# A change to a kernel

A Trainium2 kernel in Tile for eight cores. Each change is traced through the code before it is run; then its result is given, and at the end why.

## The inputs

From the reference program:

~~~python
kernel_name = 'mk_prb_d2_jaxref_r4_139f95'
~~~

The reference program's inputs, by name, type and shape, before any split over the cores:

~~~text
L0_attn_x: bfloat16 [4, 1024, 256]
L0_attn_W_qkv: bfloat16 [256, 768]
L0_attn_b_qkv: bfloat16 [768]
L0_attn_W_out: bfloat16 [256, 256]
L0_attn_b_out: bfloat16 [256]
L0_ffn_Wq: bfloat16 [256, 256]
L0_ffn_routers: bfloat16 [255, 256]
L0_ffn_leaf_keys: bfloat16 [256, 256]
L0_ffn_leaf_values: bfloat16 [256, 256]
L0_ffn_Wout_w: bfloat16 [256, 256]
L0_ffn_Wout_b: bfloat16 [256]
L1_attn_W_kqv: bfloat16 [256, 768]
L1_attn_b_kqv: bfloat16 [768]
L1_attn_W_o: bfloat16 [256, 256]
L1_attn_b_o: bfloat16 [256]
L1_ffn_router_w: bfloat16 [256, 8]
L1_ffn_gate_w: bfloat16 [8, 256, 256]
L1_ffn_up_w: bfloat16 [8, 256, 256]
L1_ffn_down_w: bfloat16 [8, 256, 256]
L1_ffn_shared_gate_w: bfloat16 [256, 512]
L1_ffn_shared_up_w: bfloat16 [256, 512]
L1_ffn_shared_down_w: bfloat16 [512, 256]
~~~

## The kernel

This version passes the check below.

~~~python
import ml_dtypes
import numpy as np
from concourse import mybir, bass
from concourse.libnrt import PhysicalAddress, get_dma_mask_from_physical, logical_to_physical_core_id
F32 = mybir.dt.float32
BF = mybir.dt.bfloat16
ACT = mybir.ActivationFunctionType
ALU = mybir.AluOpType
AX = mybir.AxisListType
POOL = mybir.EngineType.Pool
def input_shard_spec():
    return {"L0_attn_x": (("core_a", "core_b"), None, None)}
def _bf(a):
    return np.ascontiguousarray(a).astype(ml_dtypes.bfloat16)
def _phys(arm, rank):
    lg = arm.logical - arm.logical % 8 + rank
    return logical_to_physical_core_id(lg, arm.node_id_4, trn_type="TRN2")
def kernel(tc, ins, outs):
    nc = tc.nc
    out = outs[0]
    I = {k: v for k, v in ins.items()}
    par = nc.sync.partition_id() & 1
    kap = np.arange(128)
    mask_np = np.zeros((2, 128, 2, 128), np.float32)
    for p in range(2):
        for q in range(2):
            mask_np[p, :, q] = ((2 * kap + q)[:, None] <= (2 * kap + p)[None, :])
    sel_np = np.zeros((128, 4), np.float32)
    for r in range(4):
        sel_np[32 * r + 16, r] = 1.0
    pm_np = np.zeros((128, 2), np.float32)
    for m in range(2):
        pm_np[:, m] = ((kap // 16) % 2 == m)
    big = 2.0 ** 60
    LO, HI, NOK = 1e-31, 1e31, 8192
    ap_np = np.zeros((128, 16, 32), np.float32)
    bp_np = np.zeros((128, 16, 32), np.float32)
    ng_np = np.zeros((128, 4), np.float32)
    for t in range(128):
        ap_np[t, :, 16 + t % 8] = 1.0
        bp_np[t, :, 16:24] = -big
        bp_np[t, :, 16 + t % 8] = 0.0
    for r in range(4):
        for a in range(4):
            ng_np[32 * r + a, a] = -1.0
    s4_np = np.zeros((128, 32), np.float32)
    for p_ in range(128):
        s4_np[p_, 4 * (p_ // 16) + (p_ % 16) // 4] = 1.0
    m4_np = (kap[:, None] % 4 == np.arange(4)[None, :]).astype(np.float32)
    cons_np = np.concatenate([np.eye(128), s4_np, m4_np, ng_np, sel_np, pm_np, ap_np[:, 0, 16:32], bp_np[:, 0, 16:32]], 1)
    d_con = nc.inline_tensor(_bf(cons_np), "c_con")
    d_mask = nc.inline_tensor(_bf(mask_np), "c_mask")
    g0d = nc.dram_tensor("res0_again", [128, 4, 2, 2, 256], BF, kind="Internal")
    d_cT = nc.dram_tensor("cT_scratch", [2, 8, 256], BF, kind="Internal")
    from contextlib import ExitStack
    with ExitStack() as es:
        P = es.enter_context
        cp = P(tc.sbuf_pool(name="const", bufs=1))
        wk = P(tc.sbuf_pool(name="work", bufs=2))
        def ct(shape, dt, name):
            return cp.tile(shape, dt, name=name)
        con = ct([128, 206], BF, "con")
        nc.scalar.dma_start(out=con[:], in_=d_con[:, :])
        xt = ct([128, 4, 256], BF, "xt")
        gat = [ct([128, 4, 2, 2, 256], BF, f"gat{h}") for h in range(2)]
        for h in range(2):
            for b in range(4):
                (nc.vector if 4 * h + b >= 5 else nc.gpsimd).memset(gat[h][:, b], 0.0)
        xv = I["L0_attn_x"][:, :, :].rearrange("o (j i q) d -> q i (o j) d", q=2, i=128)
        for h in range(2):
            nc.sync.dma_start(out=xt[:, 2 * h:2 * h + 2], in_=xv[bass.ds(par, 1), :, 2 * h:2 * h + 2].rearrange("o i j d -> (o i) j d"))
        ident = con[:, 0:128]
        sel4 = con[:, 128:160]
        m4 = con[:, 160:164]
        negd = con[:, 164:168]
        sel = con[:, 168:172]
        pmb = con[:, 172:174]
        def load_w(name, cols, kb, eng):
            t = ct([128, kb, cols], BF, "w_" + name)
            eng.dma_start(out=t[:], in_=I[name][:, :].rearrange("(k p) c -> p k c", p=128))
            return t
        rout = ct([128, 2, 256], BF, "rout")
        nc.vector.memset(rout[:, 1, :], 0.0)
        nc.scalar.dma_start(out=rout[:, 0, :], in_=I["L0_ffn_routers"][0:128, :])
        nc.scalar.dma_start(out=rout[0:127, 1, :], in_=I["L0_ffn_routers"][128:255, :])
        Wq = load_w("L0_ffn_Wq", 256, 2, nc.scalar)
        Wqkv = load_w("L0_attn_W_qkv", 768, 2, nc.sync)
        bqkv = ct([1, 768], BF, "bqkv")
        nc.scalar.dma_start(out=bqkv[:], in_=I["L0_attn_b_qkv"][:].rearrange("(o n) -> o n", o=1))
        lval = load_w("L0_ffn_leaf_values", 256, 2, nc.sync)
        Wow = load_w("L0_ffn_Wout_w", 256, 2, nc.sync)
        WoutP = ct([128, 4, 256], BF, "WoutP")
        for c in range(2):
            nc.sync.dma_start(out=WoutP[64 * c:64 * c + 64], in_=I["L0_attn_W_out"][:, :].rearrange("(q p) c -> p q c", p=64))
        bo0 = ct([128, 256], BF, "bo0")
        nc.sync.dma_start(out=bo0[:], in_=I["L0_attn_b_out"][:].rearrange("(o n) -> o n", o=1).broadcast_to([128, 256]))
        bo1 = ct([128, 256], BF, "bo1")
        nc.sync.dma_start(out=bo1[:], in_=I["L0_ffn_Wout_b"][:].rearrange("(o n) -> o n", o=1).broadcast_to([128, 256]))
        Wkqv = load_w("L1_attn_W_kqv", 768, 2, nc.sync)
        bkqv = ct([128, 6], BF, "bkqv")
        nc.sync.dma_start(out=bkqv[:], in_=I["L1_attn_b_kqv"][:].rearrange("(m p) -> p m", p=128))
        bk, bv = bkqv[:, 0:2], bkqv[:, 4:6]
        mask = ct([128, 2, 128], BF, "mask")
        nc.sync.dma_start(out=mask[:], in_=d_mask[bass.ds(par, 1), :, :, :].rearrange("o p q c -> (o p) q c"))
        rw = load_w("L1_ffn_router_w", 8, 2, nc.sync)
        sgw = load_w("L1_ffn_shared_gate_w", 512, 2, nc.sync)
        suw = load_w("L1_ffn_shared_up_w", 512, 2, nc.sync)
        sdw = load_w("L1_ffn_shared_down_w", 256, 4, nc.sync)
        gw, uw, dw = [], [], []
        for e in range(8):
            for lst, nm in ((gw, "L1_ffn_gate_w"), (uw, "L1_ffn_up_w"), (dw, "L1_ffn_down_w")):
                t = ct([128, 2, 256], BF, f"{nm}_{e}")
                nc.sync.dma_start(out=t[:], in_=I[nm][e, :, :].rearrange("(k p) c -> p k c", p=128))
                lst.append(t)
        Wo = ct([128, 4, 256], BF, "Wo")
        wo_v = I["L1_attn_W_o"][:, :].rearrange("(m r v d) c -> r d m v c", m=2, r=4, v=2)
        bo = ct([1, 256], BF, "bo")
        nc.sync.dma_start(out=bo[:], in_=I["L1_attn_b_o"][:].rearrange("(o n) -> o n", o=1))
        WoN = load_w("L1_attn_W_o", 256, 2, nc.sync)
        halfneg = ct([128, 4], F32, "halfneg")
        nc.vector.memset(halfneg[:], -0.5)
        ones = ct([1, 128], BF, "ones")
        nc.vector.memset(ones[:], 1.0)
        zrow = ct([1, 512], BF, "zrow")
        nc.vector.memset(zrow[:], 0.0)
        An, Bn, Vn, mxp = [], [], [], []
        for i in range(2):
            for lst, nm, c0 in ((An, "An", 174), (Bn, "Bn", 190)):
                t = ct([128, 16, 32], BF, f"{nm}{i}")
                nc.vector.tensor_copy(t[:, :, 16:32], con[:, c0:c0 + 16].unsqueeze(1).broadcast_to([128, 16, 16]))
                lst.append(t)
            t = ct([128, 16, 32], BF, f"Vn{i}")
            nc.vector.memset(t[:], 0.0)
            nc.vector.memset(t[:, :, 16:17], 1.0)
            Vn.append(t)
            t = ct([128, 4, 32], BF, f"mx{i}")
            nc.vector.memset(t[:], 0.0)
            mxp.append(t)
        pm = ct([128, 2], F32, "pm")
        nc.vector.tensor_copy(pm[:], pmb)
        nc.vector.memset(Wo[:], 0.0)
        for r in range(4):
            for m in range(2):
                nc.sync.dma_start(out=Wo[32 * r:32 * r + 16, 2 * m:2 * m + 2, :], in_=wo_v[r, :, m])
        x1 = ct([128, 4, 256], F32, "x1")
        xnT = ct([128, 4, 2, 128], BF, "xnT")
        x1T = [ct([128, 2, 256], BF, f"x1T{h}") for h in range(2)]
        xall = [ct([128, 2, 2, 256], BF, f"xall{h}") for h in range(2)]
        KT = [ct([128, 2, 4, 128], BF, f"KT{h}") for h in range(2)]
        QE = [ct([128, 2, 2, 256], BF, f"QE{h}") for h in range(2)]
        V = [ct([128, 4, 16, 32], BF, f"V{h}") for h in range(2)]
        res = [ct([128, 2, 256], BF, f"res{h}") for h in range(2)]
        On = [ct([128, 4, 256], BF, f"Onh{h}") for h in range(2)]
        lall = ct([128, 2, 4, 8], F32, "lall")
        ci = ct([1, 16], mybir.dt.int32, "ci")
        flg = ct([1, 8, 16], mybir.dt.int32, "flg")
        nc.gpsimd.memset(flg[:], NOK)
        cc = P(tc.collective(replica_groups=[list(range(8))], sems=5,
                             shared_outs=[t[:] for t in xall] + [t[:] for t in gat] + [flg[:], g0d[:]]))
        def layernorm(src, dst, tiles, nm):
            n = len(tiles)
            st = wk.tile([128, n, 6], F32, name="st" + nm, tag="st")
            mv = wk.tile([128, n, 2], F32, name="mv" + nm, tag="mv")
            rs = wk.tile([128, n], F32, name="rs" + nm, tag="rs")
            ve = wk.tile([128, n], F32, name="ve" + nm, tag="ve")
            for a, j in enumerate(tiles):
                nc.vector.bn_stats(st[:, a, :], src[:, j, :])
                nc.vector.bn_aggr(mv[:, a, :], st[:, a, :])
            nc.vector.tensor_scalar(ve[:], mv[:, :, 1], 1e-5, None, ALU.add)
            nc.gpsimd.tensor_tensor(rs[:], ve[:], halfneg[:, 0:n], ALU.pow)
            for a, j in enumerate(tiles):
                nc.vector.tensor_scalar(dst[:, a, :], src[:, j, :], mv[:, a, 0:1], rs[:, a:a + 1],
                                        ALU.subtract, ALU.mult)
        psum = P(tc.psum_pool(name="psum", bufs=1))
        def s_unit():
            return psum.tile([128, 2, 512], F32, name="S", tag="S", bufs=2)
        def pt(shape, dt, name, tag):
            return psum.tile(shape, dt, name=name, tag=tag)
        alt = [0]
        def galt():
            alt[0] += 1
            return "GA" if alt[0] % 2 else "GB"
        def transposed(src, nm, tag):
            t = pt([128, 2, 256], BF, "tp" + nm, tag)
            for a in range(2):
                for b in range(2):
                    nc.tensor.transpose(t[:, b, a * 128:(a + 1) * 128], src[:, a, b * 128:(b + 1) * 128], ident)
            s = ct([128, 2, 256], BF, "T" + nm)
            nc.scalar.copy(s[:], t[:])
            return s
        def fold(lt, rhs, nm, tag):
            o = ct([128, 2, 256], BF, nm)
            gp = pt([128, 2, 256], F32, "f" + nm, tag)
            for a in range(2):
                for k in range(2):
                    nc.tensor.matmul(gp[:, a, :], lt[:, k, a * 128:(a + 1) * 128], rhs[:, k, :], start=(k == 0), stop=(k == 1))
            nc.scalar.copy(o[:], gp[:])
            return o
        wv = Wqkv[:].rearrange("p k (h c) -> p k h c", c=48)
        bv3 = bqkv[:].rearrange("o (h c) -> o h c", c=48)
        def l0_ln(H):
            xn = wk.tile([128, 2, 256], BF, name="xn", tag="xn")
            layernorm(xt, xn, [2 * H, 2 * H + 1], "a")
            return xn
        def l0_xt(H, a, xn, gt):
            j = 2 * H + a
            tp = pt([128, 2, 128], BF, "xtp", gt())
            for k in range(2):
                nc.tensor.transpose(tp[:, k, :], xn[:, a, k * 128:(k + 1) * 128], ident)
            nc.scalar.copy(xnT[:, j], tp[:])
        def l0_gate(H, a, gt, g):
            j = 2 * H + a
            zp = pt([128, 256], F32, "zp", gt())
            for k in range(2):
                nc.tensor.matmul(zp[:], xnT[:, j, k, :], FV["G"][:, k, :], start=(k == 0), stop=(k == 1))
            nc.scalar.activation(g[:, a], zp[:], ACT.Tanh, scale=0.5)
        def l0_qkv(H, a, gt):
            j = 2 * H + a
            XT = []
            for n3, dst in enumerate((An[a], Bn[a], Vn[a])):
                qp = pt([128, 16, 16], F32, "qp", gt())
                c0 = 16 * n3
                for k in range(2):
                    nc.tensor.matmul(qp[:], xnT[:, j, k, :], wv[:, k, :, c0:c0 + 16], start=(k == 0), stop=False)
                nc.tensor.matmul(qp[:], ones[:], bv3[:, :, c0:c0 + 16], start=False, stop=True)
                nc.scalar.copy(dst[:, :, 0:16], qp[:])
                T = wk.tile([128, 32, 16], BF, name=f"XT{n3}", tag=f"XT{n3}")
                nc.vector.transpose(T[:].rearrange("p t h -> p h t"), dst[:])
                XT.append(T[:].rearrange("p t h -> p (t h)"))
            return XT
        def l0_max(H, a, XT, gt):
            AT, BT, VT = XT
            mx = mxp[a]
            Vg = wk.tile([128, 4, 4, 32], BF, name="Vg", tag="Vg")
            for rp in range(2):
                S1 = s_unit()
                for tb in range(4):
                    for c in range(2):
                        cs = slice(128 * tb + 64 * c, 128 * tb + 64 * c + 64)
                        for q in range(2):
                            r = 2 * rp + q
                            nc.tensor.matmul(S1[64 * c:64 * c + 64, q, 64 * tb:64 * tb + 64], AT[32 * r:32 * r + 32, cs],
                                             BT[32 * r:32 * r + 32, cs], start=True, stop=True, tile_position=(32 * r, 64 * c))
                for tb in range(4):
                    for q in range(2):
                        r = 2 * rp + q
                        nc.tensor.matmul(S1[:, q, 256 + 32 * tb:288 + 32 * tb], VT[32 * r:32 * r + 32, 128 * tb:128 * tb + 128],
                                         ident[32 * r:32 * r + 32, 32 * r:32 * r + 32], start=True, stop=True, tile_position=(32 * r, 0))
                with nc.allow_low_precision("bf16 row max"):
                    nc.vector.tensor_reduce(mx[:, 2 * rp:2 * rp + 2, 0:4], S1[:, :, 0:256].rearrange("p r (b c) -> p r b c", c=64), AX.X, ALU.max)
                nc.scalar.copy(Vg[:, 2 * rp:2 * rp + 2], S1[:, :, 256:384].rearrange("p r (b c) -> p r b c", c=32))
            mtp = pt([128, 128], BF, "mtp", gt())
            nc.tensor.transpose(mtp[:], mx[:].rearrange("p r c -> p (r c)"), ident)
            mxT = wk.tile([128, 128], BF, name="mxT", tag="mxT")
            nc.vector.tensor_copy(mxT[:], mtp[:])
            return Vg, mxT
        def l0_exp(H, a, XT, mxT):
            AT, BT, VT = XT
            Pm = wk.tile([128, 4, 4, 128], BF, name="Pm", tag="Pm")
            for rp in range(2):
                S2 = s_unit()[:].rearrange("p r (b c) -> p r b c", c=128)
                for tb in range(4):
                    cs = slice(128 * tb, 128 * tb + 128)
                    for q in range(2):
                        r = 2 * rp + q
                        nc.tensor.matmul(S2[:, q, tb, :], BT[32 * r:32 * r + 32, cs], AT[32 * r:32 * r + 32, cs],
                                         start=True, stop=False, tile_position=(32 * r, 0))
                    for q in range(2):
                        r = 2 * rp + q
                        nc.tensor.matmul(S2[:, q, tb, :], negd[32 * r:32 * r + 32, tb:tb + 1].broadcast_to([32, 128]),
                                         mxT[32 * r:32 * r + 32, :], start=False, stop=True, tile_position=(32 * r, 0))
                nc.scalar.activation(Pm[:, 2 * rp:2 * rp + 2], S2, ACT.Exp, scale=0.25)
            return Pm
        def l0_tree(H, th):
            f = wk.tile([128, 2, 256, 2], F32, name="f", tag="f", bufs=1)
            nc.vector.tensor_scalar(f[:, :, :, 1], th[:], 0.5, 0.5, ALU.mult, ALU.add)
            nc.vector.tensor_scalar(f[:, :, :, 0], th[:], -0.5, 0.5, ALU.mult, ALU.add)
            def outer(nm, n, k, lo, hi, dt=F32):
                o = wk.tile([128, 2, n * k], dt, name=nm, tag=nm)
                nc.vector.tensor_tensor(o[:].rearrange("p a (n k) -> p a n k", k=k), lo.unsqueeze(3).broadcast_to([128, 2, n, k]), hi, ALU.mult)
                return o
            def lev(l):
                return f[:, :, (1 << l) - 1:(2 << l) - 1, :]
            def flat(l):
                return lev(l).rearrange("p a n b -> p a (n b)")
            P67 = outer("P67", 128, 2, flat(6), lev(7))
            P45 = outer("P45", 32, 2, flat(4), lev(5))
            P23 = outer("P23", 8, 2, flat(2), lev(3))
            P01 = outer("P01", 2, 2, flat(0), lev(1))
            P47 = outer("P47", 64, 4, P45[:], P67[:].rearrange("p a (n k) -> p a n k", k=4))
            P03 = outer("P03", 4, 4, P01[:], P23[:].rearrange("p a (n k) -> p a n k", k=4))
            return outer("lpb", 16, 16, P03[:], P47[:].rearrange("p a (n k) -> p a n k", k=16), BF)
        def l0_lpt(H, lpb, gt):
            lpT = wk.tile([128, 2, 2, 128], BF, name="lpT", tag="lpT")
            ltp = pt([128, 2, 2, 128], BF, "ltp", gt())
            for a in range(2):
                for k in range(2):
                    nc.tensor.transpose(ltp[:, a, k, :], lpb[:, a, k * 128:(k + 1) * 128], ident)
            nc.scalar.copy(lpT[:], ltp[:])
            return lpT
        def l0_back(H, a, Pm, Vg, lpT):
            j = 2 * H + a
            O0 = pt([128, 4, 4, 32], F32, "O0", "O")
            for r in range(4):
                for tb in range(4):
                    nc.tensor.matmul(O0[:, r, tb, 0:17], Pm[:, r, tb, :], Vg[:, r, tb, 0:17], start=True, stop=True)
            R0 = wk.tile([128, 16], F32, name="R0", tag="R0")
            nc.vector.reciprocal(R0[:].rearrange("p (r b) -> p r b", r=4), O0[:, :, :, 16])
            R4 = wk.tile([128, 16, 4], F32, name="R4", tag="R4")
            nc.vector.tensor_tensor(R4[:], R0[:].unsqueeze(2).broadcast_to([128, 16, 4]), m4.unsqueeze(1).broadcast_to([128, 16, 4]), ALU.mult)
            On4 = wk.tile([128, 16, 4, 16], BF, name="On4", tag="On4")
            for c in range(2):
                gs = slice(8 * c, 8 * c + 8)
                nc.vector.tensor_tensor(On4[:, gs], O0[:].rearrange("p r b d -> p (r b) d")[:, gs, 0:16].unsqueeze(2).broadcast_to([128, 8, 4, 16]),
                                        R4[:, gs].unsqueeze(3).broadcast_to([128, 8, 4, 16]), ALU.mult)
            CT = pt([128, 8, 32], F32, "CT", "O")
            for g8 in range(8):
                for c in range(2):
                    nc.tensor.matmul(CT[64 * c:64 * c + 64, g8, :], On4[:, 8 * c + g8].rearrange("p h d -> p (h d)"), sel4, start=True, stop=True,
                                     tile_position=(0, 64 * c))
            cT = wk.tile([128, 64, 4], BF, name="cT", tag="cT")
            (nc.vector.tensor_copy if H else nc.scalar.copy)(cT[:].rearrange("p t h -> p (t h)"), CT[:].rearrange("p b c -> p (b c)"))
            if H:
                aps = [pt([128, 256], F32, "ap", t)[:] for t in ("GA", "Y")]
            else:
                apt = s_unit()
                aps = [apt[:, 0, 0:256], apt[:, 1, 0:256]]
            for k in range(2):
                for c in range(2):
                    nc.tensor.matmul(aps[c][64 * c:64 * c + 64, :], lpT[:, a, k, 64 * c:64 * c + 64], FV["Vp"][:, k, :], start=(k == 0), stop=False,
                                     tile_position=(0, 64 * c))
            for hq in range(4):
                for c in range(2):
                    nc.tensor.matmul(aps[c][64 * c:64 * c + 64, :], cT[64 * c:64 * c + 64, :, hq], WoutP[64 * c:64 * c + 64, hq, :],
                                     start=False, stop=(hq == 3), tile_position=(64 * c, 64 * c))
            for c in range(2):
                nc.vector.tensor_tensor(x1[64 * c:64 * c + 64, j, :], aps[c][64 * c:64 * c + 64, :], xb[64 * c:64 * c + 64, j, :], ALU.add)
        def l0_end(H, gt):
            xm = wk.tile([128, 2, 256], BF, name="xm", tag="xm")
            layernorm(x1, xm, [2 * H, 2 * H + 1], "b")
            for a in range(2):
                tp = pt([128, 2, 128], BF, "xtp2", gt())
                for k in range(2):
                    nc.tensor.transpose(tp[:, k, :], xm[:, a, k * 128:(k + 1) * 128], ident)
                (nc.vector.tensor_copy if H else nc.scalar.copy)(x1T[H][:, :, a * 128:(a + 1) * 128], tp[:])
            for arm in tc.SwitchCoreId([POOL], n=512):
                r = arm.logical % 8
                me = int(arm) % 128
                nsem = 0
                for peer in (r, r ^ 1):
                    ph = _phys(arm, peer)
                    pa = PhysicalAddress.from_phys(ph)
                    mk = get_dma_mask_from_physical(me, ph)
                    cc.remote_dma(xall[H][:, r % 2], x1T[H][:], remote_sem=cc.sems[H], pid=pa.pnc,
                                  routing_id=pa.rid, dma_engine_mask=mk)
                    nsem += bin(get_dma_mask_from_physical(ph, me)).count("1")
                cc.wait_inc(cc.sems[H], nsem, acquire=[xall[H][:]])
        FV = {}
        def prep_gate():
            rT = transposed(rout, "rT", "GA")
            FV["G"] = fold(Wq, rT, "G", "O")
        def prep_leaf():
            lT = transposed(lval, "lT", "GA")
            wT = transposed(Wow, "wT", "O")
            FV["Vp"] = fold(lT, wT, "Vp", "GA")
        def layer0(H, xn, gt, first):
            l0_xt(H, 0, xn, gt)
            XT0 = l0_qkv(H, 0, gt)
            if first:
                prep_gate()
            l0_xt(H, 1, xn, gt)
            th = wk.tile([128, 2, 256], F32, name="th0", tag="th0")
            for a in range(2):
                l0_gate(H, a, gt, th)
            V0, m0 = l0_max(H, 0, XT0, gt)
            lpb = l0_tree(H, th)
            XT1 = l0_qkv(H, 1, gt)
            P0 = l0_exp(H, 0, XT0, m0)
            if first:
                prep_leaf()
            V1, m1 = l0_max(H, 1, XT1, gt)
            lpT = l0_lpt(H, lpb, gt)
            P1 = l0_exp(H, 1, XT1, m1)
            l0_back(H, 0, P0, V0, lpT)
            l0_back(H, 1, P1, V1, lpT)
            l0_end(H, gt)
        def l1_kv(H, gt):
            for i in range(4):
                l1_kv_piece(H, i, gt)
        def l1_kv_piece(H, i, gt):
            if i < 2:
                m = i
                kp = pt([128, 512], F32, "kp", gt())
                for k in range(2):
                    nc.tensor.matmul(kp[:], Wkqv[:, k, m * 128:(m + 1) * 128], xall[H][:, :, k, :], start=(k == 0), stop=(k == 1))
                nc.scalar.activation(KT[H][:, m].rearrange("p (c q) i -> p q c i", q=2), kp[:].rearrange("p (q c i) -> p q c i", q=2, c=2), ACT.Identity, bias=bk[:, m:m + 1])
            else:
                vp = pt([128, 2, 256], F32, "vp", gt())
                for c in range(2):
                    kb = 2 * (i - 2) + c
                    for k in range(2):
                        nc.tensor.matmul(vp[:, c], xall[H][:, c, k, 128 * (i - 2):128 * (i - 2) + 128], Wkqv[:, k, 512:768], start=(k == 0), stop=(k == 1))
                nc.scalar.copy(V[H][:, 2 * (i - 2):2 * (i - 2) + 2, :, 0:16], vp[:].rearrange("p c (h d) -> p c h d", d=16))
        bqf = ct([128, 2], F32, "bqf")
        def l1_q(H, gt):
            for m in range(2):
                qp = pt([128, 256], F32, "qp1", gt())
                for k in range(2):
                    nc.tensor.matmul(qp[:], Wkqv[:, k, 256 + m * 128:256 + (m + 1) * 128], x1T[H][:, k, :], start=(k == 0), stop=(k == 1))
                for v in range(2):
                    nc.vector.tensor_scalar(QE[H][:, m, v], qp[:], bqf[:, m:m + 1], pm[:, v:v + 1], ALU.add, ALU.mult)
        cbcs = [None, None]
        def l1_router(H, gt):
            l1_router_b(H, l1_router_a(H, gt), gt)
        def l1_router_a(H, gt):
            comb = wk.tile([128, 2, 8], BF, name="comb", tag="comb")
            for a in range(2):
                lp = pt([128, 8], F32, "lp", gt())
                for k in range(2):
                    nc.tensor.matmul(lp[:], x1T[H][:, k, a * 128:(a + 1) * 128], rw[:, k, :], start=(k == 0), stop=(k == 1))
                lg = wk.tile([128, 8], F32, name="lg", tag="lg")
                nc.vector.tensor_copy(lg[:], lp[:])
                t8 = wk.tile([128, 8], F32, name="t8", tag="t8")
                nc.vector.max(t8[:], lg[:])
                ng = wk.tile([128, 1], F32, name="ng", tag="ng")
                nc.vector.tensor_scalar(ng[:], t8[:, 0:1], -1.0, None, ALU.mult)
                ex = wk.tile([128, 8], F32, name="ex", tag="ex")
                sm = wk.tile([128, 1], F32, name="sm1", tag="sm1")
                nc.scalar.activation(ex[:], lg[:], ACT.Exp, bias=ng[:], accum_out=sm[:])
                nc.vector.reciprocal(sm[:], sm[:])
                nc.vector.scalar_tensor_tensor(ex[:], lg[:], t8[:, 1:2], ex[:], ALU.is_ge, ALU.mult)
                nc.vector.tensor_scalar(comb[:, a, :], ex[:], sm[:], None, ALU.mult)
            return comb
        def l1_router_b(H, comb, gt):
            ctp = pt([8, 256], BF, "ctp1", gt())
            for a in range(2):
                nc.tensor.transpose(ctp[:, a * 128:(a + 1) * 128], comb[:, a, :], ident)
            cTs = wk.tile([8, 256], BF, name="cTs", tag="cTs")
            nc.vector.tensor_copy(cTs[:], ctp[:])
            nc.sync.dma_start(out=d_cT[H], in_=cTs[:])
            cbc = wk.tile([128, 8, 256], BF, name="cbc", tag="cbc")
            nc.sync.dma_start(out=cbc[:], in_=d_cT[H].unsqueeze(0).broadcast_to([128, 8, 256]))
            cbcs[H] = cbc
        Ys = [None, None]
        blocks = [[(sgw, suw, None, sdw, f, f) for f in range(4)] +
                  [(gw[e], uw[e], e, dw[e], f, f) for e in range(8) for f in range(2)] for _ in range(2)]
        xs_c = {}
        def start_y(H):
            Ys[H] = pt([128, 2, 256], F32, "Y", "Y")
            nc.tensor.matmul(Ys[H][:], zrow[:, 0:128], zrow[:], start=True, stop=False)
        pend = []
        def moe_up(H, gt):
            gwt, uwt, e, dwt, fb, kd = blocks[H].pop(0)
            xu = x1T[H]
            if e is not None:
                if (H, e) not in xs_c:
                    xs = wk.tile([128, 2, 256], BF, name="xs", tag="xs", bufs=4)
                    nc.gpsimd.tensor_tensor(xs[:], x1T[H][:], cbcs[H][:, e, :].unsqueeze(1).broadcast_to([128, 2, 256]), ALU.mult)
                    xs_c[H, e] = xs
                xu = xs_c[H, e]
            gu = pt([128, 2, 256], F32, "gu", gt())
            for k in range(2):
                nc.tensor.matmul(gu[:, 0, :], gwt[:, k, fb * 128:(fb + 1) * 128], x1T[H][:, k, :], start=(k == 0), stop=(k == 1))
            for k in range(2):
                nc.tensor.matmul(gu[:, 1, :], uwt[:, k, fb * 128:(fb + 1) * 128], xu[:, k, :], start=(k == 0), stop=(k == 1))
            th = wk.tile([128, 256], BF, name="th", tag="th", bufs=4)
            nc.scalar.activation(th[:], gu[:, 0, :], ACT.Tanh, scale=0.5)
            sg = wk.tile([128, 256], BF, name="sg", tag="sg", bufs=4)
            nc.vector.scalar_tensor_tensor(sg[:], th[:], 1.0, gu[:, 0, :], ALU.add, ALU.mult)
            hh = wk.tile([128, 256], BF, name="hh", tag="hh", bufs=4)
            nc.vector.scalar_tensor_tensor(hh[:], gu[:, 1, :], 0.5, sg[:], ALU.mult, ALU.mult)
            pend.append((H, hh, dwt, kd))
        def moe_down():
            H, hh, dwt, kd = pend.pop(0)
            if Ys[H] is None:
                start_y(H)
            for a in range(2):
                nc.tensor.matmul(Ys[H][:, a, :], hh[:, a * 128:(a + 1) * 128], dwt[:, kd, :], start=False, stop=False)
        def units_of(H):
            prs = [(H, 0), (H, 2)] + ([(0, 0), (0, 2)] if H else [])
            return [(H, u, n, KH, kk, rp, 128 if (KH == H and kk) else 0, n == len(prs) - 1)
                    for u in range(4) for n, (KH, kk) in enumerate(prs) for rp in range(2)]
        def emit_s(st):
            H, u, n, KH, kk, rp, q0, last = st
            m, v = u // 2, u % 2
            S = s_unit()[:].rearrange("p r (c q) -> p r c q", c=2)
            for c in range(2):
                for q in range(2):
                    r = 2 * rp + q
                    nc.tensor.matmul(S[:, q, c, q0:256], KT[KH][32 * r:32 * r + 32, m, kk + c],
                                     QE[H][32 * r:32 * r + 32, m, v, q0:256], start=True, stop=True, tile_position=(32 * r, 0))
            Pt = wk.tile([128, 2, 512], BF, name="Pt", tag="Pt", bufs=5)
            Pa = Pt[:].rearrange("p r (c q) -> p r c q", c=2)
            nc.scalar.activation(Pa[:, :, :, q0:256], S[:, :, :, q0:256], ACT.Exp, scale=0.25, bias=shift[:])
            if KH == H:
                pv = Pa[:, :, :, q0:q0 + 128]
                nc.vector.tensor_tensor(pv, pv, mask[:].unsqueeze(1).broadcast_to([128, 2, 2, 128]), ALU.mult)
            return Pa
        Os = {}
        def emit_av(st, Pas):
            H, u, n, KH, kk, rp, q0, last = st
            m, v = u // 2, u % 2
            if n == 0:
                Os[H, u] = pt([128, 256], F32, "O", "O" if H or u else "GB")
            O = Os[H, u]
            for c in range(2):
                qc = q0
                for r in range(4):
                    nc.tensor.matmul(O[32 * r:32 * r + 32, qc:256], V[KH][:, kk + c, 8 * m + 2 * r + v, :],
                                     Pas[r // 2][:, r % 2, c, qc:256], start=(n == 0 and c == 0), stop=(last and c == 1), tile_position=(0, 32 * r))
        def norm(H, u, last=False):
            OT = wk.tile([128, 8, 32], F32, name="OT", tag="OT")
            nc.vector.transpose(OT[:].rearrange("p b d -> p (b d)"), Os[H, u][:])
            nc.vector.tensor_scalar(lall[:, H, u], OT[:, :, 16], 1e-36, None, ALU.max)
            if last:
                guard()
            R = wk.tile([128, 8], F32, name="R", tag="R")
            nc.vector.reciprocal(R[:], lall[:, H, u])
            Nb = wk.tile([128, 8, 32], BF, name="Nb", tag="Nb")
            nc.vector.tensor_tensor(Nb[:], OT[:], R[:].unsqueeze(2).broadcast_to([128, 8, 32]), ALU.mult)
            nc.vector.transpose(On[H][:, u], Nb[:].rearrange("p b d -> p (b d)"))
        def exact(H):
            mp = pt([128, 2, 128], BF, "mp", "GB")
            for q in range(2):
                nc.tensor.transpose(mp[:, q], mask[:, q], ident)
            nm = wk.tile([128, 2, 128], BF, name="nm", tag="Vg")
            nc.vector.tensor_scalar(nm[:], mp[:], -big, big, ALU.mult, ALU.add)
            nc.vector.tensor_scalar(QE[H][:], QE[H][:], -0.25, None, ALU.mult)
            nr = 2 - H
            for u in range(4):
                m, v = u // 2, u % 2
                O = Os[H, u] = pt([128, 256], F32, "O", "O")
                for a in range(2):
                    w = 2 * a + 2
                    n = w + 4 * H
                    for r0 in range(0, 4, nr):
                        S = s_unit()[:].rearrange("p r (c k) -> p (r c) k", k=128).rearrange("p (r c) k -> p r c k", r=nr)
                        Pq = wk.tile([128, nr, 8 // nr, 128], BF, name="Pq", tag="Pm")
                        tp = pt([128, nr, 8 // nr, 128], BF, "Ptp", "GA")
                        Pk = wk.tile([128, nr, 8 // nr, 128], BF, name="Pk", tag="Pm")
                        mxr = wk.tile([128, nr], F32, name="mxr", tag="R0")
                        for q in range(nr):
                            r = r0 + q
                            qe = QE[H][32 * r:32 * r + 32, m, v, a * 128:a * 128 + 128]
                            if H:
                                nc.tensor.matmul(S[:, q, 0:4], qe, KT[0][32 * r:32 * r + 32, m], start=True, stop=True, tile_position=(32 * r, 0))
                            nc.tensor.matmul(S[:, q, n - w:n], qe, KT[H][32 * r:32 * r + 32, m, 0:w], start=True, stop=True, tile_position=(32 * r, 0))
                        nc.vector.tensor_tensor(S[:, :, n - 2:n], S[:, :, n - 2:n], nm[:].unsqueeze(1).broadcast_to([128, nr, 2, 128]), ALU.add)
                        nc.vector.tensor_reduce(mxr[:], S[:, :, 0:n], AX.XY, ALU.min)
                        for q in range(nr):
                            nc.scalar.activation(Pq[:, q, 0:n], S[:, q, 0:n], ACT.Exp, scale=-1.0, bias=mxr[:, q:q + 1])
                            for i in range(n):
                                nc.tensor.transpose(tp[:, q, i], Pq[:, q, i], ident)
                        nc.scalar.copy(Pk[:, :, 0:n], tp[:, :, 0:n])
                        for q in range(nr):
                            r = r0 + q
                            for i in range(n):
                                KH, kk = (H, i - n + w) if i >= n - w else (0, i)
                                nc.tensor.matmul(O[32 * r:32 * r + 32, a * 128:a * 128 + 128], V[KH][:, kk, 8 * m + 2 * r + v, :],
                                                 Pk[:, q, i], start=(i == 0), stop=(i == n - 1), tile_position=(0, 32 * r))
                norm(H, u)
        def guard():
            lv = lall[:].rearrange("p h u b -> p (h u b)")
            ok = wk.tile([128, 64], F32, name="ok", tag="ok")
            nc.vector.tensor_scalar(ok[:], lv, LO, None, ALU.is_ge)
            nc.vector.scalar_tensor_tensor(ok[:], lv, HI, ok[:], ALU.is_le, ALU.mult)
            cnt = wk.tile([128, 1], BF, name="cnt", tag="cnt")
            with nc.allow_low_precision("counts up to 64"):
                nc.vector.tensor_reduce(cnt[:], ok[:], AX.X, ALU.add)
            cp_ = pt([1, 1], F32, "cp", "GA")
            nc.tensor.matmul(cp_[:], cnt[:], onec[:], start=True, stop=True)
            nc.vector.tensor_copy(ci[:], cp_[:].broadcast_to([1, 16]))
        def guarded():
            c = nc.values_load(ci[0:1, 0:1], engines=[mybir.EngineType.PE, mybir.EngineType.Activation, mybir.EngineType.DVE])
            with tc.If(c < NOK, preferred_fallthrough_block=True):
                for H in range(2):
                    exact(H)
                    project(H, range(4))
                    add_res(H)
        Zs = {}
        def project(H, us_):
            if 0 in us_:
                Zs[H] = [pt([128, 256], F32, "Z", t) for t in ("Y", "GB")]
            for u in us_:
                for a in range(2):
                    nc.tensor.matmul(Zs[H][a][:], On[H][:, u, a * 128:(a + 1) * 128], Wo[:, u, :], start=(u == 0), stop=(u == 3))
        def close_y(H):
            nc.tensor.matmul(Ys[H][:], zrow[:, 0:128], zrow[:], start=False, stop=True)
            nc.vector.tensor_tensor(x1b[:, 2 * H:2 * H + 2, :], Ys[H][:], x1b[:, 2 * H:2 * H + 2, :], ALU.add)
        def add_res(H):
            for a in range(2):
                nc.vector.tensor_tensor(res[H][:, a, :], Zs[H][a][:], x1b[:, 2 * H + a, :], ALU.add)
        ov = out[:, :, :].rearrange("b (j i p) d -> i b j (p d)", p=2, i=128)
        def send(H, again=False):
            for arm in tc.SwitchCoreId([POOL], n=512):
                r = arm.logical % 8
                me = int(arm) % 128
                ph = _phys(arm, 0)
                pa = PhysicalAddress.from_phys(ph)
                mk = get_dma_mask_from_physical(me, ph)
                to = dict(pid=pa.pnc, routing_id=pa.rid, dma_engine_mask=mk)
                n = sum(2 * bin(get_dma_mask_from_physical(_phys(arm, q), me)).count("1") for q in range(8))
                for a in range(2):
                    cc.remote_dma(gat[H][:, r // 2, a, r % 2], res[H][:, a], remote_sem=cc.sems[2 + H], **to)
                if again:
                    cc.remote_dma(flg[:, r], ci[:], remote_sem=cc.sems[4], **to)
                    cc.remote_dma(g0d[:, r // 2, :, r % 2], res[0][:], remote_sem=cc.sems[4], **to)
                if r == 0:
                    cc.wait_inc(cc.sems[2 + H], n, acquire=[gat[H][:]])
                    if again:
                        cc.wait_inc(cc.sems[4], n, acquire=[g0d[:], flg[:]])
            for a, eng in ((0, nc.sync), (1, nc.scalar if H else nc.sync)):
                eng.dma_start(out=ov[:, :, 2 * H + a, :], in_=gat[H][:, :, a].rearrange("i b p d -> i b (p d)"))
        def redo():
            fm = wk.tile([1, 1], mybir.dt.int32, name="fm", tag="fm")
            nc.vector.tensor_reduce(fm[:], flg[:], AX.XY, ALU.min)
            c = nc.values_load(fm[0:1, 0:1], engines=[mybir.EngineType.SP])
            with tc.If(c < NOK, preferred_fallthrough_block=True):
                for a in range(2):
                    nc.sync.dma_start(out=ov[:, :, a, :], in_=g0d[:, :, a].rearrange("i b p d -> i b (p d)"))
        shift = ct([128, 1], F32, "shift")
        onec = ct([128, 1], BF, "onec")
        nc.vector.memset(onec[:], 1.0)
        nc.vector.memset(shift[:], -24.0)
        xn0 = l0_ln(0)
        xn1 = l0_ln(1)
        xb = ct([128, 4, 256], F32, "xb")
        bo01 = ct([128, 256], F32, "bo01")
        nc.gpsimd.tensor_tensor(bo01[:], bo0[:], bo1[:], ALU.add)
        for h in range(2):
            nc.gpsimd.tensor_tensor(xb[:, 2 * h:2 * h + 2], xt[:, 2 * h:2 * h + 2], bo01[:].unsqueeze(1).broadcast_to([128, 2, 256]), ALU.add)
        yg = [0]
        def gt0():
            yg[0] += 1
            return "GB" if yg[0] % 2 else "Y"
        layer0(0, xn0, gt0, True)
        tc.keep_in_program_order(nc.vector.tensor_copy(bqf[:], bkqv[:, 2:4]))
        b2 = ct([128, 256], F32, "b2")
        x1b = x1
        b2p = pt([128, 256], F32, "b2p", "GB")
        nc.tensor.matmul(b2p[:], ones[:], bo[:], start=True, stop=False)
        for m in range(2):
            nc.tensor.matmul(b2p[:], bv[:, m:m + 1].broadcast_to([128, 128]), WoN[:, m, :], start=False, stop=(m == 1))
        nc.scalar.copy(b2[:], b2p[:])
        nc.gpsimd.tensor_tensor(x1b[:, 0:2], x1[:, 0:2], b2[:].unsqueeze(1).broadcast_to([128, 2, 256]), ALU.add)
        for h in range(2):
            nc.gpsimd.memset(V[h][:], 0.0)
            nc.gpsimd.memset(V[h][:, :, :, 16:17], 1.0)
        gb = lambda: "GB"
        def prologue():
            for i in range(4):
                l1_kv_piece(0, i, gb)
            l1_q(0, gb)
            l1_router(0, gb)
        layer0(1, xn1, lambda: "GA", False)
        prologue()
        with tc.manual_schedule(engines={mybir.EngineType.PE}):
            nc.gpsimd.tensor_tensor(x1b[:, 2:4], x1[:, 2:4], b2[:].unsqueeze(1).broadcast_to([128, 2, 256]), ALU.add)
            us = units_of(0) + units_of(1)
            nu = len(us)
            extra = {}
            for i in range(4):
                extra[11 + i] = [lambda i=i: l1_kv_piece(1, i, galt)]
            extra.setdefault(13, []).append(lambda: l1_q(1, galt))
            cm1 = []
            extra.setdefault(15, []).append(lambda: cm1.append(l1_router_a(1, galt)))
            extra.setdefault(18, []).append(lambda: l1_router_b(1, cm1[0], galt))
            Pts = {0: emit_s(us[0]), 1: emit_s(us[1])}
            skip = {0, 1, 2, 3, 4, 5, 6, 47}
            cur = 0
            lastav = None
            for i in range(nu + 2):
                for f in extra.pop(i, []):
                    f()
                if i == 29:
                    z0 = pt([128, 2, 256], F32, "Z0", galt())
                    for a in range(2):
                        for u in range(4):
                            nc.tensor.matmul(z0[:, a], On[0][:, u, a * 128:(a + 1) * 128], Wo[:, u, :], start=(u == 0), stop=(u == 3))
                    nc.vector.tensor_tensor(res[0][:], z0[:], x1b[:, 0:2], ALU.add)
                    send(0)
                up = 0
                if i < nu and i not in skip:
                    if not blocks[cur] and cur == 0:
                        while pend:
                            moe_down()
                        close_y(0)
                        cur = 1
                    if blocks[cur]:
                        moe_up(cur, galt)
                        up = 1
                if i + 2 < nu:
                    Pts[i + 2] = emit_s(us[i + 2])
                if i >= 2 and i % 2 == 0:
                    st = us[i - 1]
                    emit_av(st, [Pts.pop(i - 2), Pts.pop(i - 1)])
                    if st[7]:
                        if i == nu:
                            assert not blocks[1] and not pend
                            close_y(1)
                            project(1, range(3))
                        norm(st[0], st[1], i == nu)
                while len(pend) > (1 if up else 0):
                    moe_down()
            while blocks[1]:
                moe_up(1, galt)
                if len(pend) > 1:
                    moe_down()
            while pend:
                moe_down()
            for k in sorted(extra):
                for f in extra[k]:
                    f()
            project(1, range(3, 4))
            add_res(1)
            guarded()
            send(1, True)
            redo()
~~~

## The check

Each version is built for the chip and then run in the instruction-level simulator with its race detector on. The run must end, and the outputs must be finite and agree with the reference within bounds. A version can fail by a data race, a semaphore race, a deadlock, NaN or inf, wrong values, a read of memory that it has not written, or a refusal by the build. The simulator fills memory that was never written with NaN and refuses most reads of bytes that still belong to an earlier tile. Tile gives a tile its slot at its first write; tiles of one tag take their slots in the order in which the code first writes them, while other ready work may be reordered; a deadlock over slots is found when the kernel is built.

## Change 1, to the kernel above

~~~diff
--- before.py
+++ after.py
@@ -651,7 +651,6 @@
             for i in range(4):
                 l1_kv_piece(0, i, gb)
             l1_q(0, gb)
-            l1_router(0, gb)
         layer0(1, xn1, lambda: "GA", False)
         prologue()
         with tc.manual_schedule(engines={mybir.EngineType.PE}):
@@ -663,10 +662,13 @@
                 extra[11 + i] = [lambda i=i: l1_kv_piece(1, i, galt)]
             extra.setdefault(13, []).append(lambda: l1_q(1, galt))
             cm1 = []
+            cm0 = []
+            extra[4] = [lambda: cm0.append(l1_router_a(0, lambda: "GA"))]
+            extra[7] = [lambda: l1_router_b(0, cm0[0], galt)]
             extra.setdefault(15, []).append(lambda: cm1.append(l1_router_a(1, galt)))
             extra.setdefault(18, []).append(lambda: l1_router_b(1, cm1[0], galt))
             Pts = {0: emit_s(us[0]), 1: emit_s(us[1])}
-            skip = {0, 1, 2, 3, 4, 5, 6, 47}
+            skip = {0, 1, 2, 3, 4, 12, 47, 30}
             cur = 0
             lastav = None
             for i in range(nu + 2):
~~~

### Trace

1. Hunks.
 - Hunk 1 drops `l1_router(0, gb)` from `prologue()`: two `lp` tiles and one `ctp1` on PSUM tag GB, plus `comb`, `cTs`, `d_cT[0]`, `cbc` and the binding `cbcs[0]`.
 - Hunk 2 puts the same two halves in the PE-ordered loop: `l1_router_a(0, ...)` at i=4 on GA, `l1_router_b(0, cm0[0], galt)` at i=7.
 - Hunk 2 also changes `skip` from {0..6, 47} to {0..4, 12, 30, 47}. This moves MoE blocks, `pend`, tag Y and the GA/GB alternation.

2. Count of trips. `units_of(0)` gives 4·2·2 = 16 and `units_of(1)` gives 4·4·2 = 32, so nu = 48. `skip` still has eight members below 48, leaving 40 `moe_up` calls for 2·20 blocks. Does `assert not blocks[1] and not pend` hold at i=48? The last block goes at i=46. At i=47, up=0, so `while len(pend) > (1 if up else 0)` empties `pend`. The assert holds.

3. Is `cbcs[0]` bound before use? H=0 blocks run at i=5,6,7,8 (shared, `e is None`), then e=0 at i=9, the first to read `cbcs[H][:, e, :]`. `l1_router_b` ran at i=7, and extras precede `moe_up`. `cm0[0]` was appended at i=4. Both dictionary keys are free: the others are 11 to 14, 15 and 18. The name checks close.

4. Does the router meet the attention tile on GB? `Os[0,0]` takes `"O" if H or u else "GB"`. Its first write is in `emit_av` at i=2 and its last at i=4, followed by `norm`'s transpose read. At i=4 the extras run before that last `emit_av`. A GB request there would wait for a later PE instruction in fixed PE order, a cycle. But the call passes `lambda: "GA"`, so both `lp` tiles go to GA. The second `lp` waits only for the DVE copy `lg <- lp` of the first, which needs no later PE work.

5. Alternation afterwards. No `galt` call precedes i=5, so i=5 takes GA, after the `lp` copies. i=6 takes GB, whose previous holder finishes with `norm` at i=4; its last PE write stands earlier in PE order. At i=7 `ctp1` takes GA (released by the `hh` op of i=5) and `gu` takes GB. From u=1 on, attention uses tag O, so GA/GB hold only short-lived tiles. `z0` at i=29 is read by one DVE add, which needs step 6.

6. Y and `x1b`. The first `moe_down` is at i=6 and opens Y for H=0. The earlier Y holder is `l0_back`'s `ap`, read by the `x1` add, before the loop. H=0 blocks occupy 5..11 (7) and 13..25 (13), twenty in all. At i=26 `pend` is drained and `close_y(0)` adds into `x1b[:, 0:2]`, before the read at i=29. `start_y(1)` comes at i=27 and waits for that add only. H=1 blocks run 26..29, then 31..46: twenty. Their first expert is at i=31, while `cbcs[1]` is bound at i=18. Closed.

7. Does PE stall for ever at i=7? The transposes need `comb`, made by DVE and ACT from `lp` at i=4. The chain needs `lg`, `t8`, `ng`, an Exp and a reciprocal, none reading PE output issued after i=4. `xs` at i=9 needs the `cbc` DMA and GpSimd; neither waits on later PE work.

8. Work-pool slots. `comb`, `cbc`, `cTs`, `lg`, `t8` and the rest have two buffers. `comb` for H=0 is finished with at i=7, before H=1's at i=15. `cbc` holds both halves in two buffers. `hh` has four against at most two pending; `xs` has four, each dead after its second f block. No new tile or shape appears, so space does not grow.

9. DRAM scratch. `d_cT[H]` is still written from `cTs`, then read for `cbc`, in that code order. The Trainium skill's DMA page says one queue does not order two DMAs and that the reader must wait on the writer's semaphore. Tile generates this from the write and read of `d_cT[0]`. The router for H=1 uses the other row. Closes.

10. Cross-core work. `send(0)` stays at i=29, and core 0's wait is met by peers whose sends need nothing later from core 0. At the end, `project(1, range(3))` takes Y after `close_y(1)` and GB after the last `gu`; `cp` takes GA. None holds a slot that PE needs earlier.

11. Weighing: no fault found. The riskiest new access is `lp` at i=4 while `Os[0,0]` holds GB; `lambda: "GA"` closes it. The remaining doubt is an unseen scheduler effect. The forecast is a pass.

Verdict before the run: it passes the check (chance of passing: 90 in 100).

### Result

The version passed the check.

## Why change 1 passed

A near version deadlocked:

~~~text
concourse.bass_interp.DeadlockException: Deadlock detected!
Tile lp_4355 (needed by I-4356, InstMatmult from kernel.py::420) is waiting for a slot of tag 'GB' of pool 'psum' (bufs=1); all of that tag's slots are held by O_4322.
If the tiles on a line above must be live at the same time, raise bufs= for their tag or give some of them another tag.
Core 0, ins I-4357, InstMatmult from kernel.py::420 deadlocked waiting for instruction I-4356, InstMatmult from kernel.py::420 to start in instruction I-4357
Core 0, ins I-4359, InstTensorCopy from kernel.py::422 deadlocked waiting for instruction I-4357, InstMatmult from kernel.py::420 to complete in instruction I-4359
[cut]
~~~

From that version to this one:

~~~diff
--- before.py
+++ after.py
@@ -664,5 +664,5 @@
             cm1 = []
             cm0 = []
-            extra[4] = [lambda: cm0.append(l1_router_a(0, galt))]
+            extra[4] = [lambda: cm0.append(l1_router_a(0, lambda: "GA"))]
             extra[7] = [lambda: l1_router_b(0, cm0[0], galt)]
             extra.setdefault(15, []).append(lambda: cm1.append(l1_router_a(1, galt)))
~~~

The place most easily broken is the PSUM tag of the router's `lp` tiles at i=4. For H=0, u=0, `emit_av` runs as `Os[H, u] = pt([128, 256], F32, "O", "O" if H or u else "GB")`: its first write is at i=2, its last matmuls at i=4. The loop runs `extra.pop(i, [])` before `emit_av`, and the whole block sits under `tc.manual_schedule(engines={mybir.EngineType.PE})`, so PE keeps the written order. GB has one slot. An `lp` on GB at i=4 would wait for the attention tile's release, which needs matmuls issued later on PE and then `norm`'s read on DVE.

The near version did that. It passed `galt`, whose first call gives GA and second GB, so one of the two `lp` tiles asked for GB. Its message says so: `lp_4355` waits for tag 'GB', held by `O_4322`.

Here `lambda: "GA"` sends both tiles to GA; the second waits only for `nc.vector.tensor_copy(lg[:], lp[:])` of the first. It also leaves the `galt` count untouched, so `moe_up` takes GA at i=5 and GB at i=6, when the attention tile's last PE write and `norm` are already behind it. The deciding rule comes from code and message.

On a chip. No chip run of this version is shown, and a pass in the simulator leaves that open.

The trace in hindsight. The forecast was right. Step 4 decided it: it named the GB tile, the fixed PE order and the `lambda: "GA"` that avoids the cycle; the near version's message confirms that cycle. Step 5 carries the alternation on correctly: GA at i=5, GB at i=6, `ctp1` on GA and `gu` on GB at i=7. The recount of blocks holds: 7 + 13 for H=0, 4 + 16 for H=1, and `pend` empty at i=48. Step 8 closes the space question without a total, but adds no tile or shape. Step 9 relies on Tile ordering the two `d_cT[0]` DMAs, and the clean run settles that for the simulator. The pass also settles the doubt about an unseen scheduler effect in step 11.

To carry over. When work moves into a PE-ordered loop, check at its new trip which tile holds each single-slot PSUM tag it asks for, and whether that tile's last PE write is issued only later. Count a shared tag alternator call by call.
